# A change to a kernel

A Trainium2 kernel in raw Bass. Each change is traced through the code before it is run; then its result is given, and at the end why.

## The inputs

From the reference program:

~~~python
kernel_name = 'mk_gnn_ffn_d2_gnn_r16_1f936d'
~~~

The reference program's inputs, by name, type and shape:

~~~text
x: float32 [625, 512]
src: int32 [20000]
dst: int32 [20000]
L0_gnn_W_conv: float32 [512, 128]
L0_gnn_b_conv: float32 [128]
L0_gnn_W_lin: float32 [128, 512]
L0_gnn_b_lin: float32 [512]
L0_ffn_Wa: float32 [3, 160, 160]
L0_ffn_ba: float32 [3, 160]
L0_ffn_Ws: float32 [3, 160, 160]
L0_ffn_bs: float32 [3, 160]
L1_gnn_W: float32 [3, 512, 512]
L1_gnn_b: float32 [3, 512]
L1_ffn_Wr: float32 [15, 512]
L1_ffn_br: float32 [15]
L1_ffn_W1: float32 [16, 512, 2048]
L1_ffn_b1: float32 [16, 2048]
L1_ffn_W2: float32 [16, 2048, 512]
L1_ffn_b2: float32 [16, 512]
~~~

## The kernel

This version passes the check below. Parts that the changes do not touch are left out, as marked.

~~~python
from contextlib import ExitStack
import numpy as np
import concourse.bass as bass
from concourse import mybir
F32 = mybir.dt.float32
BF16 = mybir.dt.bfloat16
F16 = mybir.dt.float16
I32 = mybir.dt.int32
U32 = mybir.dt.uint32
ALU = mybir.AluOpType
ACT = mybir.ActivationFunctionType
AX = mybir.AxisListType
N_NODES, DIM, N_EDGES = 625, 512, 20000
NCH = 5
NC = N_NODES // NCH
KD = DIM // 128
HALF = (N_NODES + 1) // 2
NPAD = 2 * HALF
HALVES = ((0, HALF), (HALF, N_NODES))
EPS = 1e-5
RING = 4
GROUP = RING * NC
EG = N_EDGES // GROUP
LAST = NC + 2
SW = NPAD + 2
DW = NC + 1
ACT_D = 2
GE = 160
GM, GT = 128, GE - 128
CASES = 4
NT = CASES + 1
NF = 5
RESULT = 100
NE, HID = 16, 2048
MH = HID // 128
SA, SB_ = 64, 32
ROWS = SA + SB_
FIXED = 2
MORE = (N_NODES - 1) // SA
MAX_PAIRS = NE // 2 + -(-MORE // 2)
TAB = 2 * MAX_PAIRS
ROUND = 12582912.0
EMPTY = 8192.0
def build(nc, x, src, dst, Wconv, bconv, Wlin, blin, Wa, ba, Ws, bs, Wg, bg, Wr, br, W1, b1, W2, b2, out):
    ctx = ExitStack()
    with ctx:
        ctx.enter_context(nc.allow_non_contiguous_dma(reason="small bias columns"))
        def sb(name, shape, dt=F32):
            return ctx.enter_context(nc.sbuf_tensor(name, shape, dt))
        def sem(name):
            return ctx.enter_context(nc.semaphore(name))
        w1_sb = [sb(f"w1_{b}", [128, KD, HID]) for b in range(2)]
        w2_sb = [sb(f"w2_{b}", [128, MH, DIM]) for b in range(2)]
        xs = sb("xs", [128, NCH, DIM])
        xn = sb("xn", [128, NCH, DIM])
        XT = sb("XT", [128, 4 * NPAD])
        H = sb("H", [128, NCH * DIM])
        FB = sb("FB", [128, 4 * NPAD])
        C = sb("C", [128, NCH, NPAD])
        G = sb("G", [128, KD * DIM])
# ... lines 61 to 86 left out
        tab = small[0:1, 684:684 + TAB + 2].bitcast(I32)
        offs = small[:, 518:518 + (TAB + 2) * NCH].rearrange("p (t c) -> p t c", c=NCH)
        P = ctx.enter_context(nc.psum_tensor("P", [128, 8, 512], F32))
        x_dram = nc.dram_tensor("normed_rows", [N_NODES, DIM], F32, kind="Internal").ap()
        sqd = H[:, 1512:1512 + ACT_D * DW // 2].bitcast(BF16).rearrange("p (r n) -> p r n", r=ACT_D)
        S = H[:, 0:RING * SW // 2].bitcast(BF16).rearrange("p (r n) -> p r n", r=RING)
        D = H[:, RING * SW // 2:RING * (SW + DW) // 2].bitcast(BF16).rearrange("p (r n) -> p r n", r=RING)
# ... lines 94 to 115 left out
        def ffn_features(layer, t):
            if t < CASES:
                return (FB if layer else XT)[:, t * N_NODES:(t + 1) * N_NODES]
            return H[:, layer * N_NODES:(layer + 1) * N_NODES]
        def ffn_group(g):
            layer, h, t = g // (2 * NT), g // NT % 2, g % NT
            return (layer, t) + HALVES[h]
# ... lines 123 to 125 left out
        wr_nat = XT[0:15, 1280:1280 + DIM]
        h_sb = H[:, 0:3 * DIM].rearrange("p (t n) -> p t n", t=3)
        xT = [H[:, 1536 + b * KD * SA:1536 + (b + 1) * KD * SA].rearrange("p (k s) -> p k s", k=KD) for b in range(2)]
        xTB = H[:, 2048:2048 + KD * SB_].rearrange("p (k s) -> p k s", k=KD)
        hT = FB[:, 0:MH * SA].rearrange("p (m s) -> p m s", m=MH)
        hTB = FB[:, MH * SA:MH * ROWS].rearrange("p (m s) -> p m s", m=MH)
        y_sb = [XT[:, 1024 + b * 256:1280 + b * 256] for b in range(2)]
        y_sbB = XT[:, 384:512]
        sel = XT[:, 1792:1792 + NCH * SA].rearrange("p (c s) -> p c s", c=NCH)
        x_row = XT[:, 0:256]
        x_rowB = XT[0:2 * SB_, 512:768]
        in_tile = C[:, :, :].rearrange("p c n -> p (c n)")[:, 0:(TAB + 2) * NCH].rearrange("p (t c) -> p t c", c=NCH)
        tok_tile = C[:, :, :].rearrange("p c n -> p (c n)")[:, 160:160 + (TAB + 2) * NCH].rearrange("p (t c) -> p t c", c=NCH)
        slots = C[:, :, :].rearrange("p c n -> p (c n)")[:, 320:320 + NCH * SA].rearrange("p (c s) -> p c s", c=NCH)
        slotsB = C[:, :, :].rearrange("p c n -> p (c n)")[:, 640:640 + NCH * SB_].rearrange("p (c s) -> p c s", c=NCH)
        rows_f = C[:, :, :].rearrange("p c n -> p (c n)")[:, 960:960 + 3 * (TAB + 2)].rearrange("p (a t) -> p a t", a=3)
        rows_i = C[:, :, :].rearrange("p c n -> p (c n)")[:, 1060:1060 + 3 * (TAB + 2)].bitcast(I32).rearrange("p (a t) -> p a t", a=3)
        row_in, row_inB, row_outB, *row_out = (C[:, :, :].rearrange("p c n -> p (c n)")[:, 920 + i:921 + i].bitcast(I32) for i in range(5))
        row_inB = row_inB[0:2 * SB_, :]
        half_ofB = C[:, :, :].rearrange("p c n -> p (c n)")[:, 940:941]
        spos = C[:, :, :].rearrange("p c n -> p (c n)")[:, 930:930 + NCH]
        b1_nat = G[0:2 * NE, 0:HID // 2]
        b1T = G[:, 1536:1536 + NE * (MH + 1)].rearrange("p (e m) -> p e m", e=NE)
        b1T_flat = G[:, 1536:1536 + NE * (MH + 1)]
        bT = [G[:, 1824 + b * (MH + 1):1824 + (b + 1) * (MH + 1)] for b in range(2)]
        b2_rows = G[:, 1024:1024 + DIM]
        part, half_of, quarter_of, part_t = (small[:, 756 + i:757 + i] for i in range(4))
        token = small[:, 721:721 + NCH]
        def sv(at, *dims):
            n = int(np.prod(dims))
            v = small[:, at:at + n]
            names = " ".join(f"d{i}" for i in range(len(dims)))
            if len(dims) > 1:
                v = v.rearrange(f"p ({names}) -> p {names}", **{f"d{i}": d for i, d in enumerate(dims)})
            return v
        leaf = sv(150, NCH, NE)
        keys = sv(716, NCH)
        oh16 = small[:, 230:230 + NCH * NE // 2].bitcast(BF16).rearrange("p (c e) -> p c e", e=NE)
        s_edges, s_x, s_wconv, s_blin, s_cols = (sem(n) for n in ("edges_in", "x_in", "wconv_in", "blin_in", "cols_in"))
        s_wlin, s_ffnw, s_win, s_gw, s_bg2 = (sem(n) for n in ("wlin_in", "ffnw_in", "win_in", "gnnw_in", "bg2_in"))
        s_w1 = [sem(f"w1_in{b}") for b in range(2)]
        s_w2 = [[sem(f"w2_in{b}_{h}") for h in range(2)] for b in range(2)]
        s_iota, s_ident, s_rev, s_ones, s_loops, s_winz = (sem(n) for n in
            ("iota_ready", "ident_ready", "rev_ready", "ones_ready", "loops_ready", "win_cleared"))
        s_pool = sem("pool_chain")
        s_wz = sem("ffn_weights_cleared")
        s_dve = sem("dve_chain")
        s_var, s_std, s_ln = sem("var_ready"), sem("std_ready"), sem("layernorm_ready")
        s_tp, s_tpc = sem("transposed"), sem("transposed_copied")
        s_h0, s_h0c = sem("h0_ready"), sem("h0_copied")
# ... lines 176 to 188 left out
        s_gh, s_ghc, s_ga, s_gac, s_x3 = (sem(n) for n in ("gnn_h", "gnn_h_copied", "gnn_agg", "gnn_agg_copied", "x3_ready"))
        s_lg, s_oh, s_rank, s_table = (sem(n) for n in ("logits", "onehot16", "ranks", "table_ready"))
        s_wrz, s_fold, s_lgT, s_lgc = (sem(n) for n in ("router_cleared", "fold_ready", "logits_by_feature", "logits_copied"))
        s_b2, s_b1, s_b1T, s_b1Tc = (sem(n) for n in
            ("b2_in", "b1_in", "b1_transposed", "b1_copied"))
        s_b2z, s_xst, s_ost, s_slots, s_rows, s_idx = (sem(n) for n in
            ("b2_cleared", "normed_stored", "x3_stored", "slots_ready", "slot_rows", "row_numbers"))
# ... lines 196 to 199 left out
        s_xrow, s_xrowc = sem("tile0_rows"), sem("tile0_rows_copied")
        s_xT, s_xTc = sem("tile_transposed"), sem("tile_copied")
        s_h, s_hc, s_hT, s_gelu, s_l2 = (sem(n) for n in ("hidden_bank", "hidden_copied", "hidden_transposed", "gelu_done", "expert_out"))
        s_bTc, s_ycp, s_w1u = sem("tile_bias_copied"), sem("y_copied"), sem("w1_rows_used")
        s_xTB, s_xTBc, s_hB, s_hBc, s_hTB, s_geluB, s_l2B = (sem(n) for n in ("more_transposed",
            "more_copied", "more_hidden", "more_hidden_copied", "more_hidden_transposed", "more_gelu", "more_out"))
        block = ctx.enter_context(nc.Block())
        ALL_CHUNKS = ((0, NCH),)
        LAST_CHUNKS = ((0, 3), (3, 4), (4, 5))
        def rows16(n):
            return ((0, n // 16 * 16), (n // 16 * 16, n))
        n_ffnw = [0]
        @block.sync
        def _(sp):
# ... lines 214 to 216 left out
            for a, b in rows16(NC):
                sp.dma_start(xs[a:b, :, :], xv[a:b]).then_inc(s_x, 16)
            sp.dma_start(wconv, Wconv.rearrange("(k p) n -> p k n", p=128)).then_inc(s_wconv, 16)
            sp.wait_ge(s_wz, 1)
# ... lines 221 to 245 left out
                for s in range(2):
                    for f0, i0 in ((0, 0), (2, 35)):
                        for f in range(2):
                            r = 2 * (f0 + f) + s
                            sp.dma_start(win[r:r + 1, 2 * q + s, :], w[0, :, i0 + f:i0 + f + 1].rearrange("o a -> a o")).then_inc(s_win, 16)
                    sp.dma_start(win[8 + s:9 + s, 2 * q + s, :], b[0:1, :]).then_inc(s_win, 16)
            for b in range(2):
                for j in range(2):
                    sp.dma_start(w1_sb[b][:, 2 * j:2 * j + 2, :],
                                 W1[b, j * 256:(j + 1) * 256, :].rearrange("(p r) n -> p r n", r=2)).then_inc(s_w1[b], 16)
                for h in range(2):
                    sp.dma_start(w2_sb[b][:, 8 * h:8 * h + 8, :],
                                 W2[b, h * HID // 2:(h + 1) * HID // 2, :].rearrange("(p m) n -> p m n", p=128)).then_inc(s_w2[b][h], 16)
            sp.wait_ge(s_blk, NCH)
            sp.dma_start(blin_b[0:NC, :], blin.rearrange("(a n) -> a n", a=1).to_broadcast([NC, DIM])).then_inc(s_blin, 16)
            sp.wait_ge(s_h0, 2)
            sp.dma_start(wlin, Wlin).then_inc(s_wlin, 16)
            sp.wait_ge(s_y3, 3)
            for l in range(3):
                if l:
                    sp.wait_ge(s_gh, NCH * l)
                sp.dma_start(Gw, Wg[l].rearrange("(k p) n -> p k n", p=128)).then_inc(s_gw, 16)
                if l == 0:
                    sp.dma_start(bg2_b[0:NC, :], bg[2:3, :].to_broadcast([NC, DIM])).then_inc(s_bg2, 16)
            sp.wait_ge(s_gh, NCH * 3)
            sp.dma_start(b1_nat, b1.rearrange("e (h n) -> (e h) n", h=2)).then_inc(s_b1, 16)
            sp.wait_ge(s_b2z, 1)
            sp.dma_start(b2_rows[0:NE, :], b2).then_inc(s_b2, 16)
            for c in range(NCH):
                sp.wait_ge(s_x3, c + 1)
                for a, b in rows16(NC):
                    sp.dma_start(out[c * NC + a:c * NC + b, :], xs[a:b, c, :]).then_inc(s_ost, 16)
                sp.wait_ge(s_ln, 3 * NCH + c + 1)
                for a, b in rows16(NC):
                    sp.dma_start(x_dram[c * NC + a:c * NC + b, :], xn[a:b, c, :]).then_inc(s_xst, 16)
            sp.wait_ge(s_table, 1)
            last = sp.value_load(npairs_t[0:1, 0:1], min_val=NE // 2 - 1, max_val=MAX_PAIRS - 1)
            with sp.Fori(0, last) as p:
                for b in range(2):
                    done = 2 * p + b + 1
                    e = sp.value_load(tab[0:1, bass.ds(done + 1, 1)], min_val=0, max_val=NE - 1)
                    for j in range(2):
                        if j == 0:
                            sp.wait_ge(s_w1u, (done - 1) * (KD - 1) + 2)
                        else:
                            sp.wait_ge(s_h, done * 2)
                        sp.dma_start(w1_sb[b][:, 2 * j:2 * j + 2, :],
                                     W1[bass.ds(e, 1), j * 256:(j + 1) * 256, :].rearrange("a (p r) n -> p (a r) n", r=2)).then_inc(s_w1[b], 16)
                    for h in range(2):
                        sp.wait_ge(s_l2, 4 * (done - 1) + 2 * h + 2)
                        sp.dma_start(w2_sb[b][:, 8 * h:8 * h + 8, :],
                                     W2[bass.ds(e, 1), h * HID // 2:(h + 1) * HID // 2, :].rearrange("a (p m) n -> p (a m) n", p=128)).then_inc(s_w2[b][h], 16)
        @block.gpsimd
        def _(pool):
            n = [0]
            def link(ins):
                n[0] += 1
                ins.then_inc(s_pool, 1)
                pool.wait_ge(s_pool, n[0])
            nc.gpsimd.iota(iota_i[:, :], pattern=[[1, NPAD]], base=0, channel_multiplier=0).then_inc(s_iota, 1)
            nc.gpsimd.iota(part_i, pattern=[[0, 1]], base=0, channel_multiplier=1)
            nc.gpsimd.iota(rev_i, pattern=[[0, NCH * 4], [-1, 16]], base=16, channel_multiplier=0).then_inc(s_rev, 1)
# ... lines 308 to 315 left out
            nc.gpsimd.affine_select(out=tri16[:, :], in_=ones16[:, :], compare_op=ALU.is_gt, fill=0.0, base=0,
                                    pattern=[[1, 128]], channel_multiplier=-1).then_inc(s_ones, 1)
            nc.gpsimd.memset(S[:, :, NPAD:SW], 1.0).then_inc(s_ones, 1)
            link(nc.gpsimd.memset(loops[:, :], 0.0))
            nc.gpsimd.affine_select(out=ident16, in_=ident16, compare_op=ALU.not_equal, fill=1.0, base=0,
# ... lines 321 to 324 left out
            pool.wait_ge(s_fTc, 1)
            nc.gpsimd.tensor_tensor(xs[0:NC, :, :], xs[0:NC, :, :], xn[0:NC, :, :], ALU.add).then_inc(s_xsum, 1)
            pool.wait_ge(s_gh, NCH * 3)
            nc.gpsimd.memset(b2_rows, 0.0).then_inc(s_b2z, 1)
            pool.sem_inc(s_yfree, 2)
            pool.wait_ge(s_xst, 16 * 2 * NCH)
            pool.wait_ge(s_table, 1)
            last = pool.value_load(npairs_t[0:1, 0:1], min_val=NE // 2 - 1, max_val=MAX_PAIRS - 1)
            pool.wait_ge(s_idx, 3)
            def hold(sem, value):
                pool.wait_ge(sem, value)
                pool.sem_inc(s_held, 1)
            def pick(to, which, i, count):
                nc.gpsimd.tensor_copy(to, rows_i[0:to.shape[0], which, bass.ds(i, 1)]).then_inc(s_rin, 1)
                hold(s_rin, count)
            def gather(i, count):
                pick(row_in, 0, i, count)
                nc.gpsimd.indirect_dma_start(out=x_row, out_offset=None, in_=x_dram.rearrange("t (g n) -> (t g) n", g=2),
                                             in_offset=bass.IndirectOffsetOnAxis(ap=row_in, axis=0),
                                             bounds_check=2 * N_NODES - 1, oob_is_err=False).then_inc(s_xr, 16)
            def scatter(i, b, count):
                pick(row_out[b], 0, i, count)
                nc.gpsimd.indirect_dma_start(out=out.rearrange("t (g n) -> (t g) n", g=2),
                                             out_offset=bass.IndirectOffsetOnAxis(ap=row_out[b], axis=0), in_=y_sb[b], in_offset=None,
                                             bounds_check=2 * N_NODES - 1, oob_is_err=False, compute_op=ALU.add).then_inc(s_yst[b], 16)
            pool.wait_ge(s_xT, 1)
            gather(1, 1)
            pick(row_inB, 2, 2 * last, 2)
            pool.wait_ge(s_rowB, 1)
            nc.gpsimd.indirect_dma_start(out=x_rowB, out_offset=None, in_=x_dram.rearrange("t (g n) -> (t g) n", g=2),
                                         in_offset=bass.IndirectOffsetOnAxis(ap=row_inB, axis=0),
                                         bounds_check=2 * N_NODES - 1, oob_is_err=False).then_inc(s_xrB, 16)
            pool.wait_ge(s_ost, 16 * 2 * NCH)
            with pool.Fori(0, last) as p:
                for b in range(2):
                    i = 2 * p + b
                    hold(s_xT, i + 2)
                    gather(i + 2, 2 * i + 3)
                    hold(s_ycp, i + 2)
                    scatter(i, b, 2 * i + 4)
                    hold(s_yst[b], 16 * p + 16)
                    pool.sem_inc(s_yfree, 1)
            hold(s_ycp, 2 * last + 2)
            scatter(2 * last, 0, 4 * last + 3)
            pick(row_outB, 1, 2 * last, 4 * last + 4)
            pool.wait_ge(s_ycpB, 1)
            nc.gpsimd.indirect_dma_start(out=out.rearrange("t (g n) -> (t g) n", g=4),
                                         out_offset=bass.IndirectOffsetOnAxis(ap=row_outB, axis=0), in_=y_sbB, in_offset=None,
                                         bounds_check=4 * N_NODES - 1, oob_is_err=False, compute_op=ALU.add).then_inc(s_ystB, 16)
            hold(s_ycp, 2 * last + 3)
            scatter(2 * last + 1, 1, 4 * last + 5)
            for b in range(2):
                hold(s_yst[b], 16 * last + 16)
            pool.wait_ge(s_ystB, 16)
        @block.scalar
        def _(act):
            batch_no = [0]
            def sqrt_var(batches=ALL_CHUNKS):
                for first, end in batches:
                    batch_no[0] += 1
                    act.wait_ge(s_var, batch_no[0])
                    nc.scalar.activation(rstd[0:NC, first:end], rstd[0:NC, first:end], ACT.Sqrt).then_inc(s_std, 1)
            tp_no = [0]
            def copy_chunk(c, bank):
                tp_no[0] += 1
                act.wait_ge(s_tp, tp_no[0])
                nc.scalar.activation(XTn[:, :, c * NC:(c + 1) * NC], P[:, bank, 0:KD * NC].rearrange("p (k n) -> p k n", k=KD),
                                     ACT.Copy).then_inc(s_tpc, 1)
            def copy_transposed(bank=0):
                for c in range(NCH):
                    copy_chunk(c, bank + c)
# ... lines 396 to 416 left out
            def into_c(t):
                b0, cols = 2 * (t % 3), slice(t * NC, (t + 1) * NC)
                act.wait_ge(s_turned, t + 1)
                nc.scalar.activation(C[0:NC, 0:4, cols], P[0:NC, b0, 0:4 * NC].rearrange("p (m n) -> p m n", m=4), ACT.Copy)
                nc.scalar.activation(C[0:NC, 4, cols], P[0:NC, b0 + 1, 0:NC], ACT.Copy).then_inc(s_A, 1)
# ... lines 422 to 454 left out
            for g in range(1, 4 * NT, 2):
                layer, t, a, b = ffn_group(g)
                act.wait_ge(s_fm, g + 1)
                nc.scalar.activation(ffn_features(layer, t)[:, a:b], P[:, g % 8, 0:b - a], ACT.Relu,
                                     bias=(bf_c[:, t:t + 1] if layer else 0.0)).then_inc(s_fa, 1)
            act.wait_ge(s_y3, 2)
            nc.scalar.activation(y3T[:, HALF:N_NODES], P[0:2 * CASES, 5, 0:N_NODES - HALF], ACT.Identity, bias=b3_c[:, 0:1]).then_inc(s_y3c, 1)
            sqrt_var()
            copy_transposed()
            for l in range(2):
                for g in range(2 * KD):
                    m, (a, b) = g // 2, HALVES[g % 2]
                    act.wait_ge(s_ga, l * (2 * KD) + g + 1)
                    nc.scalar.activation(XTn[:, m, a:b], P[:, (5 + g) % 8, 0:b - a], ACT.Relu,
                                         bias=bg_c[:, l, m:m + 1]).then_inc(s_gac, 1)
# ... lines 470 to 480 left out
            def tile_out(p, b, end=False):
# ... lines 482 to 484 left out
                for rd in range(2):
                    act.wait_ge(s_hT, 2 * i + rd + 1)
                    for j in range(8):
                        m, c = 8 * rd + j, 2 * (j % 4) + j // 4
# ... lines 489 to 498 left out
                act.wait_ge(s_yfree, i + 1)
                act.wait_ge(s_l2, 4 * i + 4)
                nc.scalar.activation(y_sb[b], P[:, 7, 0:256], ACT.Copy).then_inc(s_ycp, 1)
                if more:
                    act.wait_ge(s_l2B, 1)
# ... lines 504 to 510 left out
        def _(pe):
            def keep_warm(n, data, bank=7):
                for _ in range(n):
                    nc.tensor.matmul(P[:, bank, 0:DIM], ident[0:NC, :], data, start=True, stop=True)
# ... lines 515 to 550 left out
            def turn_block(t):
                pe.wait_ge(s_ct, t + 1)
                for m in range(NCH):
                    tr = nc.tensor.transpose(P[0:NC, 2 * (t % 3) + m // 4, (m % 4) * NC:(m % 4 + 1) * NC],
                                             ct[t % 2][:, m * NC:(m + 1) * NC], ident[0:NC, 0:NC])
                tr.then_inc(s_turned, 1)
            def transpose_chunk(c, bank):
                for k in range(KD):
                    t = nc.tensor.transpose(P[:, bank, k * NC:(k + 1) * NC], xn[0:NC, c, k * 128:(k + 1) * 128], ident[0:NC, 0:NC])
                t.then_inc(s_tp, 1)
            def conv_chunk(c, bank, at):
                pe.wait_ge(s_tpc, c + 1)
                for k in range(KD):
                    mm = nc.tensor.matmul(P[0:NC, bank, at:at + 128], XTn[:, k, c * NC:(c + 1) * NC],
                                          wconv[:, k, :], start=(k == 0), stop=(k == KD - 1))
                if c >= 3:
                    mm.then_inc(s_h0, 1)
# ... lines 568 to 594 left out
            def transpose_norm(bank=0):
                ln_no[0] += 1
                for c in range(NCH):
                    pe.wait_ge(s_ln, (ln_no[0] - 1) * NCH + c + 1)
                    transpose_chunk(c, bank + c)
# ... lines 600 to 620 left out
            for g in range(4 * NT):
# ... lines 622 to 624 left out
                if layer and t == 0:
                    done = g - 2 * NT + NT
                    pe.wait_ge(s_fd, (done + 1) // 2)
                    pe.wait_ge(s_fa, done // 2)
                bank = P[:, g % 8, 0:b - a]
                if layer == 0:
# ... lines 631 to 642 left out
            for h, (a, b) in enumerate(HALVES):
                done = 2 * NT + (h + 1) * NT
                pe.wait_ge(s_fd, (done + 1) // 2)
                pe.wait_ge(s_fa, done // 2)
                for t in range(NT):
                    mm = nc.tensor.matmul(P[0:2 * CASES, 4 + h, 0:b - a], w3_T[:, t, :], ffn_features(1, t)[:, a:b],
# ... lines 649 to 658 left out
            def gnn_h(l, first=False):
                pe.wait_ge(s_gw, 16 * (l + 1))
                for c in range(NCH):
                    if first:
                        pe.wait_ge(s_tpc, NCH + c + 1)
                    for k in range(KD):
                        if not first and c == 0 and k in (0, KD - 1):
                            pe.wait_ge(s_gac, l * (2 * KD) - (2 if k == 0 else 0))
                        mm = nc.tensor.matmul(P[0:NC, c, :], XTn[:, k, c * NC:(c + 1) * NC], Gw[:, k, :], start=(k == 0), stop=(k == KD - 1))
                    mm.then_inc(s_gh, 1)
            gnn_h(0, first=True)
            with pe.Fori(0, 2) as l:
                for g in range(2 * KD):
                    m, (a, b) = g // 2, HALVES[g % 2]
                    for c in range(NCH):
                        if g == 0:
                            pe.wait_ge(s_ghc, l * NCH + c + 1)
                        mm = nc.tensor.matmul(P[:, (5 + g) % 8, 0:b - a], Hn[0:NC, c, m * 128:(m + 1) * 128], C[0:NC, c, a:b],
                                              start=(c == 0), stop=(c == NCH - 1))
                    mm.then_inc(s_ga, 1)
                gnn_h(l + 1)
            for t in range(NCH):
                for c in range(NCH):
                    if t == 0:
                        pe.wait_ge(s_ghc, 2 * NCH + c + 1)
                    mm = nc.tensor.matmul(P[0:NC, (5 + t) % 8, :], C[0:NC, c, t * NC:(t + 1) * NC], Hn[0:NC, c, :],
                                          start=(c == 0), stop=(c == NCH - 1))
                mm.then_inc(s_ga, 1)
            def logits(bank, a, b):
                for k in range(KD):
                    mm = nc.tensor.matmul(P[32 * k:32 * (k + 1), bank, 0:b - a], wr_T[:, k, :], XTn[:, k, a:b], start=True, stop=True)
                mm.then_inc(s_lgT, 1)
            def logit_rows(c):
                return nc.tensor.matmul(P[0:NC, 1, c * 16:(c + 1) * 16], lgT[:, c * NC:(c + 1) * NC], fold, start=True, stop=True)
# ... lines 693 to 714 left out
            mm.then_inc(s_rank, 1)
            pe.wait_ge(s_b1, 16)
            for r in range(8):
                t = nc.tensor.transpose(P[:, 5, r * 2 * NE:(r + 1) * 2 * NE], b1_nat.rearrange("p (n r) -> p r n", r=8)[:, r, :], ident[0:2 * NE, 0:2 * NE])
            t.then_inc(s_b1T, 1)
            def turn_rows(i):
                for j in range(2):
                    t = nc.tensor.transpose(P[:, 6, 256 + j * 128:256 + (j + 1) * 128], x_row.rearrange("p (n r) -> p r n", r=2)[:, j, :], ident[:, :])
                t.then_inc(s_xT, 1)
            keep_warm(4, xn[0:NC, 0, :], bank=4)
            pe.wait_ge(s_sel, 1)
            for c in range(NCH):
                for g in range(2):
                    mm = nc.tensor.matmul(P[g * SA:(g + 1) * SA, 6, 0:256], sel[0:NC, c, :], xn[0:NC, c, g * 256:(g + 1) * 256],
                                          start=(c == 0), stop=(c == NCH - 1))
            mm.then_inc(s_xrow, 1)
            pe.wait_ge(s_xrowc, 1)
            turn_rows(0)
            pe.wait_ge(s_slots, 1)
            for which, n, at in ((0, SA, slots), (1, SB_, slotsB), (2, SB_, slotsB)):
                for c in range(NCH):
                    for g in range(2 if which == 2 else 128 // n):
                        mm = nc.tensor.matmul(P[g * n:(g + 1) * n, 7, which * 32:which * 32 + TAB + 2], at[0:NC, c, :],
                                              tok_tile[0:NC, :, c], start=(c == 0), stop=(c == NCH - 1), skip_group_check=True)
            mm.then_inc(s_rows, 1)
            pe.wait_ge(s_table, 1)
            last = pe.value_load(npairs_t[0:1, 0:1], min_val=NE // 2 - 1, max_val=MAX_PAIRS - 1)
            pe.wait_ge(s_b2z, 1)
            pe.wait_ge(s_b2, 16)
            def tile(p, b, end=False):
                i = 2 * p + b
                more = end and b == 0
                pe.wait_ge(s_xTc, i + 1)
                pe.wait_ge(s_w1[b], 32 * (p + 1))
                w1a = w1_sb[b][:, :, :].rearrange("p k (h n g r) -> p k h g n r", h=2, g=2, r=4)
                def first_a(h, k):
                    for g in range(2):
                        mm = nc.tensor.matmul(P[g * SA:(g + 1) * SA, h, :], xT[b][:, k, :], w1a[:, k, h, g],
                                              start=(k == 0), stop=(k == KD - 1))
                    if k == KD - 1:
                        mm.then_inc(s_h, 1)
                    elif h == 1:
                        mm.then_inc(s_w1u, 1)
                def first_b(k):
                    for g in range(4):
                        mm = nc.tensor.matmul(P[g * SB_:(g + 1) * SB_, 2, :], xTB[:, k, :], w1a[:, k, g // 2, g % 2],
                                              start=(k == 0), stop=(k == KD - 1))
                    if k == KD - 1:
                        mm.then_inc(s_hB, 1)
                def turn(to, h):
                    for j in range(4):
                        t = nc.tensor.transpose(P[:, to, j * 128:(j + 1) * 128], h_sb[:, h, j * 128:(j + 1) * 128], ident[:, :])
                    return t
                for k in range(KD):
                    first_a(0, k)
                if more:
                    pe.wait_ge(s_xTBc, 1)
                for k in range(KD):
                    first_a(1, k)
                    if more:
                        first_b(k)
                    if k == 0:
                        pe.wait_ge(s_hc, 2 * i + 1)
                        turn(3, 0).then_inc(s_hT, 1)
                pe.wait_ge(s_bTc, i + 1)
                pe.wait_ge(s_ycp, i + 1)
                for g in range(2):
                    nc.tensor.matmul(P[g * SA:(g + 1) * SA, 7, 0:256], bT[b][:, MH:MH + 1].to_broadcast([128, SA]),
                                     b2_rows[:, g * 256:(g + 1) * 256], start=True, stop=False)
                if not (end and b):
                    pe.wait_ge(s_xr, 16 * i + 16)
                    turn_rows(i + 1)
                pe.wait_ge(s_hc, 2 * i + 2)
                turn(4, 1).then_inc(s_hT, 1)
                def second_a(q):
                    if q % 2 == 0:
                        pe.wait_ge(s_w2[b][q // 2], 16 * (p + 1))
                    pe.wait_ge(s_gelu, 4 * i + q + 1)
                    for m in range(4 * q, 4 * q + 4):
                        for g in range(2):
                            mm = nc.tensor.matmul(P[g * SA:(g + 1) * SA, 7, 0:256], hT[:, m, :], w2_sb[b][:, m, g * 256:(g + 1) * 256],
                                                  start=False, stop=(m == MH - 1))
                    mm.then_inc(s_l2, 1)
                def second_b(q):
                    pe.wait_ge(s_geluB, q + 1)
                    if q == 0:
                        for g in range(4):
                            nc.tensor.matmul(P[g * SB_:(g + 1) * SB_, 5, 0:128], bT[b][:, MH:MH + 1].to_broadcast([128, SB_]),
                                             b2_rows[:, g * 128:(g + 1) * 128], start=True, stop=False)
                    for m in range(4 * q, 4 * q + 4):
                        for g in range(4):
                            mm = nc.tensor.matmul(P[g * SB_:(g + 1) * SB_, 5, 0:128], hTB[:, m, :], w2_sb[b][:, m, g * 128:(g + 1) * 128],
                                                  start=False, stop=(m == MH - 1))
                    return mm
                second_a(0)
                if more:
                    pe.wait_ge(s_hBc, 1)
                    turn(0, 2).then_inc(s_hTB, 1)
                for q in range(1, 4):
                    second_a(q)
                if more:
                    for q in range(4):
                        mm = second_b(q)
                    mm.then_inc(s_l2B, 1)
            with pe.Fori(0, last) as p:
                for b in range(2):
                    tile(p, b)
            pe.wait_ge(s_xrB, 16)
            pe.wait_ge(s_hc, 4 * last)
            pe.sem_inc(s_peh, 1)
            for r in range(2):
                t = nc.tensor.transpose(P[:, 1, r * 2 * SB_:(r + 1) * 2 * SB_], x_rowB.rearrange("p (n r) -> p r n", r=2)[:, r, :],
                                        ident[0:2 * SB_, 0:2 * SB_])
            t.then_inc(s_xTB, 1)
            for b in range(2):
                tile(last, b, end=True)
        @block.vector
        def _(dve):
            n = [0]
            def link(ins):
                n[0] += 1
                ins.then_inc(s_dve, 1)
                dve.wait_ge(s_dve, n[0])
# ... lines 838 to 878 left out
            def onehots(t):
                lo_g = dve.value_load(ranges[0:1, 0, t:t + 1], min_val=0, max_val=EG - 1)
                length = dve.value_load(ranges[0:1, 1, t:t + 1], min_val=1, max_val=EG)
                base = dve.value_load(ranges[0:1, 2, t:t + 1], min_val=0, max_val=NCH * EG)
                even = t * NC - t % 2
                with dve.Fori(0, length) as u:
                    for j in range(RING):
                        dve.wait_ge(s_used, (base + u) * RING + j + 1)
                        hot = ts(S[0:NC, j, 0:NPAD], iota[0:NC, :], ef[0:NC, 0, j, bass.ds(lo_g + u, 1)], None, ALU.is_equal)
                        if j >= ACT_D:
                            hot = ts(D[0:NC, j, :], iota[0:NC, even:even + DW], ef[0:NC, 1, j, bass.ds(lo_g + u, 1)], None, ALU.is_equal)
                        hot.then_inc(s_onehot, 1)
            def invert(t):
                dve.wait_ge(s_sq, t + 1)
                nc.vector.reciprocal(dis_c[0:NC, t:t + 1], dis_c[0:NC, t:t + 1]).then_inc(s_disc, 1)
            batch_no = [0]
            def norm(chunk_ready=None, batches=ALL_CHUNKS):
                for first, end in batches:
# ... lines 897 to 908 left out
                    for c in range(first, end):
                        ts(xn[0:NC, c, :], xs[0:NC, c, :], mv[0:NC, c, 0:1], rstd[0:NC, c:c + 1], ALU.subtract, ALU.mult).then_inc(s_ln, 1)
            onehots(0)
            dve.wait_ge(s_x, 32)
# ... lines 913 to 928 left out
            def x1_chunk(c):
                dve.wait_ge(s_lin, c + 1)
                tt(xs[0:NC, c, :], xs[0:NC, c, :], P[0:NC, c, :], ALU.add).then_inc(s_x1, 1)
                dve.wait_ge(s_x1, c + 1)
            norm(x1_chunk)
# ... lines 934 to 995 left out
            def x3_chunk(c):
                dve.wait_ge(s_ga, 4 * KD + c + 1)
                link(tt(xn[0:NC, c, :], P[0:NC, (5 + c) % 8, :], bg2_b[0:NC, :], ALU.add))
                stt(xs[0:NC, c, :], xn[0:NC, c, :], 0.0, xs[0:NC, c, :], ALU.max, ALU.add).then_inc(s_x3, 1)
                dve.wait_ge(s_x3, c + 1)
            norm(x3_chunk, LAST_CHUNKS)
# ... lines 1002 to 1020 left out
            nc.vector.tensor_copy(oh16[0:NC], leaf[0:NC]).then_inc(s_oh, 1)
            nc.vector.memset(x_rowB, 0.0).then_inc(s_rowB, 1)
            cnt16, top, big, cap, jump, extra = (sv(230 + 16 * i, NE) for i in (3, 4, 5, 6, 7, 8))
            cmp, val, le = sv(374, NE, MORE), sv(518, NCH, NE), keys
# ... lines 1025 to 1050 left out
            tt(sel[0:NC], iota[0:NC, 0:SA].unsqueeze(1).to_broadcast([NC, NCH, SA]),
               le[0:NC, :].unsqueeze(2).to_broadcast([NC, NCH, SA]), ALU.is_equal).then_inc(s_sel, 1)
            link(ts(more[:, 0:5], iota[:, 0:5], 2.0, cnt16[:, NE - 1:NE], ALU.mult, ALU.is_lt))
            link(nc.vector.tensor_reduce(more[:, 5:6], more[:, 0:5], AX.X, ALU.add))
# ... lines 1055 to 1073 left out
            link(stt(eidf, one, tmp[:, 2:3], eid, ALU.mult, ALU.add))
            nc.vector.tensor_copy(tab[0:1, :], eidf[0:1, :]).then_inc(s_table, 1)
            link(ts(row, pos, float(NE), float(SB_), ALU.min, ALU.mult))
            link(stt(one, pos, float(SA), row, ALU.mult, ALU.add))
# ... lines 1078 to 1080 left out
            nc.vector.tensor_copy(b1T[:, :, 0:MH].rearrange("p e (q r) -> p e q r", r=8),
                                  P[:, 5, 0:256].rearrange("p (r e q) -> p e q r", r=8, q=2))
            nc.vector.tensor_copy(b1T[:, :, MH], ident[:, 0:NE]).then_inc(s_b1Tc, 1)
            def copy_inputs(i, b):
                dve.wait_ge(s_xT, i + 1)
                nc.vector.tensor_copy(xT[b].rearrange("p (g j) s -> p j g s", g=2),
                                      P[:, 6, 256:512].rearrange("p (j g s) -> p j g s", j=2, g=2)).then_inc(s_xTc, 1)
            dve.wait_ge(s_table, 1)
            dve.wait_ge(s_xrow, 1)
            nc.vector.tensor_copy(x_row, P[:, 6, 0:256]).then_inc(s_xrowc, 1)
            copy_inputs(0, 0)
# ... lines 1092 to 1102 left out
            tt(slotsB[0:NC], iota[0:NC, SA:ROWS].unsqueeze(1).to_broadcast([NC, NCH, SB_]),
               spos[0:NC, :].unsqueeze(2).to_broadcast([NC, NCH, SB_]), ALU.is_equal).then_inc(s_slots, 1)
            link(ts(half_ofB, part, float(SB_), -2.0, ALU.is_ge, ALU.add))
            dve.wait_ge(s_rows, 1)
            for which, per, of in ((0, 2.0, half_of), (1, 4.0, quarter_of), (2, 2.0, half_ofB)):
# ... lines 1108 to 1110 left out
                link(stt(rows_f[0:rows, which, :], v, per, rows_f[0:rows, which, :], ALU.mult, ALU.add))
                ts(rows_i[0:rows, which, :], rows_f[0:rows, which, :], of[0:rows, :], None, ALU.add).then_inc(s_idx, 1)
            dve.wait_ge(s_b1Tc, 1)
            last = dve.value_load(npairs_t[0:1, 0:1], min_val=NE // 2 - 1, max_val=MAX_PAIRS - 1)
            def tile_copies(p, b, end=False):
                i = 2 * p + b
                e = dve.value_load(tab[0:1, bass.ds(i, 1)], min_val=0, max_val=NE - 1)
                for t in range(2):
                    dve.wait_ge(s_h, 2 * i + t + 1)
                    nc.vector.tensor_copy(h_sb[:, t, :].rearrange("p (r n) -> p r n", r=4), P[:, t, :].rearrange("p (n r) -> p r n", r=4)).then_inc(s_hc, 1)
                    if t == 0:
                        nc.vector.tensor_copy(bT[b], b1T_flat[:, bass.ds(e * (MH + 1), MH + 1)]).then_inc(s_bTc, 1)
                if end and b == 0:
                    dve.wait_ge(s_hB, 1)
                    nc.vector.tensor_copy(h_sb[:, 2, :].rearrange("p (r n) -> p r n", r=4), P[:, 2, :].rearrange("p (n r) -> p r n", r=4)).then_inc(s_hBc, 1)
                if not (end and b):
                    copy_inputs(i + 1, 1 - b)
            with dve.Fori(0, last) as p:
                for b in range(2):
                    tile_copies(p, b)
            dve.wait_ge(s_xTB, 1)
            nc.vector.tensor_copy(xTB.rearrange("p (g r) s -> p r g s", g=2),
                                  P[:, 1, 0:KD * SB_].rearrange("p (r g s) -> p r g s", r=2, g=2)).then_inc(s_xTBc, 1)
            for b in range(2):
                tile_copies(last, b, end=True)
_INS = ["x", "src", "dst", "L0_gnn_W_conv", "L0_gnn_b_conv", "L0_gnn_W_lin", "L0_gnn_b_lin", "L0_ffn_Wa", "L0_ffn_ba",
        "L0_ffn_Ws", "L0_ffn_bs", "L1_gnn_W", "L1_gnn_b", "L1_ffn_Wr", "L1_ffn_br", "L1_ffn_W1", "L1_ffn_b1",
        "L1_ffn_W2", "L1_ffn_b2"]
def kernel(**inputs):
    import numpy as _np
    import concourse.bacc as _bacc
    from concourse import mybir as _mybir
    from concourse.bass_utils import run_bass_kernel_spmd as _run
    nc = _bacc.Bacc("TRN2", target_bir_lowering=False, num_devices=1)
    arrays, args = {}, []
    for name in _INS:
        a = _np.ascontiguousarray(inputs[name])
        arrays[f"in_{name}"] = a
        args.append(nc.dram_tensor(f"in_{name}", a.shape, _mybir.dt.from_np(a.dtype), kind="ExternalInput").ap())
    args.append(nc.dram_tensor("out_0", (N_NODES, DIM), _mybir.dt.float32, kind="ExternalOutput").ap())
# ... lines 1151 to 1154 left out
~~~

## The check

Each version is built for the chip and then run in the instruction-level simulator with its race detector on. The run must end, and the outputs must be finite and agree with the reference within bounds. A version can fail by a data race, a semaphore race, a deadlock, NaN or inf, wrong values, a read of memory that it has not written, or a refusal by the build. The simulator fills memory that was never written with NaN and refuses most reads of bytes that still belong to an earlier tile.

## Change 1, to the kernel above

~~~diff
--- before.py
+++ after.py
@@ -35,7 +35,7 @@
 MH = HID // 128
 SA, SB_ = 64, 32
 ROWS = SA + SB_
-FIXED = 2
+FIXED = 3
 MORE = (N_NODES - 1) // SA
 MAX_PAIRS = NE // 2 + -(-MORE // 2)
 TAB = 2 * MAX_PAIRS
@@ -134,21 +134,22 @@
         sel = XT[:, 1792:1792 + NCH * SA].rearrange("p (c s) -> p c s", c=NCH)
         x_row = XT[:, 0:256]
         x_rowB = XT[0:2 * SB_, 512:768]
-        in_tile = C[:, :, :].rearrange("p c n -> p (c n)")[:, 0:(TAB + 2) * NCH].rearrange("p (t c) -> p t c", c=NCH)
-        tok_tile = C[:, :, :].rearrange("p c n -> p (c n)")[:, 160:160 + (TAB + 2) * NCH].rearrange("p (t c) -> p t c", c=NCH)
-        slots = C[:, :, :].rearrange("p c n -> p (c n)")[:, 320:320 + NCH * SA].rearrange("p (c s) -> p c s", c=NCH)
-        slotsB = C[:, :, :].rearrange("p c n -> p (c n)")[:, 640:640 + NCH * SB_].rearrange("p (c s) -> p c s", c=NCH)
-        rows_f = C[:, :, :].rearrange("p c n -> p (c n)")[:, 960:960 + 3 * (TAB + 2)].rearrange("p (a t) -> p a t", a=3)
-        rows_i = C[:, :, :].rearrange("p c n -> p (c n)")[:, 1060:1060 + 3 * (TAB + 2)].bitcast(I32).rearrange("p (a t) -> p a t", a=3)
-        row_in, row_inB, row_outB, *row_out = (C[:, :, :].rearrange("p c n -> p (c n)")[:, 920 + i:921 + i].bitcast(I32) for i in range(5))
+        maps = C[:, :, :].rearrange("p c n -> p (c n)")[:, HID:NCH * NPAD]
+        in_tile, tok_tile = (maps[:, i * 140:i * 140 + (TAB + 2) * NCH].rearrange("p (t c) -> p t c", c=NCH) for i in range(2))
+        slots = maps[:, 280:280 + NCH * SA].rearrange("p (c s) -> p c s", c=NCH)
+        slotsB = maps[:, 600:600 + NCH * SB_].rearrange("p (c s) -> p c s", c=NCH)
+        rows_f = maps[:, 760:760 + 3 * (TAB + 2)].rearrange("p (a t) -> p a t", a=3)
+        rows_i = maps[:, 850:850 + 3 * (TAB + 2)].bitcast(I32).rearrange("p (a t) -> p a t", a=3)
+        row_in, row_inB, row_outB, *row_out = (maps[:, 940 + i:941 + i].bitcast(I32) for i in range(5))
         row_inB = row_inB[0:2 * SB_, :]
-        half_ofB = C[:, :, :].rearrange("p c n -> p (c n)")[:, 940:941]
-        spos = C[:, :, :].rearrange("p c n -> p (c n)")[:, 930:930 + NCH]
-        b1_nat = G[0:2 * NE, 0:HID // 2]
-        b1T = G[:, 1536:1536 + NE * (MH + 1)].rearrange("p (e m) -> p e m", e=NE)
-        b1T_flat = G[:, 1536:1536 + NE * (MH + 1)]
-        bT = [G[:, 1824 + b * (MH + 1):1824 + (b + 1) * (MH + 1)] for b in range(2)]
-        b2_rows = G[:, 1024:1024 + DIM]
+        half_ofB = maps[:, 950:951]
+        spos = maps[:, 955:955 + NCH]
+        b1_nat = H[0:2 * NE, 0:HID // 2]
+        b1T = FB[:, 1536:1536 + NE * (MH + 1)].rearrange("p (e m) -> p e m", e=NE)
+        b1T_flat = FB[:, 1536:1536 + NE * (MH + 1)]
+        bT = [FB[:, 1824 + b * (MH + 1):1824 + (b + 1) * (MH + 1)] for b in range(2)]
+        w1_two = [G[:, 0:HID]] + [a[:, :, :].rearrange("p c n -> p (c n)")[:, 0:HID] for a in (C, xs, xn)]
+        b2_rows = FB[:, 1900:1900 + DIM]
         part, half_of, quarter_of, part_t = (small[:, 756 + i:757 + i] for i in range(4))
         token = small[:, 721:721 + NCH]
         def sv(at, *dims):
@@ -163,7 +164,8 @@
         oh16 = small[:, 230:230 + NCH * NE // 2].bitcast(BF16).rearrange("p (c e) -> p c e", e=NE)
         s_edges, s_x, s_wconv, s_blin, s_cols = (sem(n) for n in ("edges_in", "x_in", "wconv_in", "blin_in", "cols_in"))
         s_wlin, s_ffnw, s_win, s_gw, s_bg2 = (sem(n) for n in ("wlin_in", "ffnw_in", "win_in", "gnnw_in", "bg2_in"))
-        s_w1 = [sem(f"w1_in{b}") for b in range(2)]
+        s_w1 = [[sem(f"w1_in{b}_{j}") for j in range(2)] for b in range(2)]
+        s_w1_two = sem("w1_in_tile2")
         s_w2 = [[sem(f"w2_in{b}_{h}") for h in range(2)] for b in range(2)]
         s_iota, s_ident, s_rev, s_ones, s_loops, s_winz = (sem(n) for n in
             ("iota_ready", "ident_ready", "rev_ready", "ones_ready", "loops_ready", "win_cleared"))
@@ -252,7 +254,7 @@
             for b in range(2):
                 for j in range(2):
                     sp.dma_start(w1_sb[b][:, 2 * j:2 * j + 2, :],
-                                 W1[b, j * 256:(j + 1) * 256, :].rearrange("(p r) n -> p r n", r=2)).then_inc(s_w1[b], 16)
+                                 W1[b, j * 256:(j + 1) * 256, :].rearrange("(p r) n -> p r n", r=2)).then_inc(s_w1[b][j], 16)
                 for h in range(2):
                     sp.dma_start(w2_sb[b][:, 8 * h:8 * h + 8, :],
                                  W2[b, h * HID // 2:(h + 1) * HID // 2, :].rearrange("(p m) n -> p m n", p=128)).then_inc(s_w2[b][h], 16)
@@ -268,7 +270,10 @@
                 if l == 0:
                     sp.dma_start(bg2_b[0:NC, :], bg[2:3, :].to_broadcast([NC, DIM])).then_inc(s_bg2, 16)
             sp.wait_ge(s_gh, NCH * 3)
-            sp.dma_start(b1_nat, b1.rearrange("e (h n) -> (e h) n", h=2)).then_inc(s_b1, 16)
+            def first_of_two(k):
+                j, r = k // 2, k % 2
+                sp.dma_start(w1_two[k], W1[2, j * 256:(j + 1) * 256, :].rearrange("(p r) n -> p r n", r=2)[:, r, :]).then_inc(s_w1_two, 16)
+            first_of_two(0)
             sp.wait_ge(s_b2z, 1)
             sp.dma_start(b2_rows[0:NE, :], b2).then_inc(s_b2, 16)
             for c in range(NCH):
@@ -278,23 +283,42 @@
                 sp.wait_ge(s_ln, 3 * NCH + c + 1)
                 for a, b in rows16(NC):
                     sp.dma_start(x_dram[c * NC + a:c * NC + b, :], xn[a:b, c, :]).then_inc(s_xst, 16)
+            sp.wait_ge(s_ga, 4 * KD + NCH)
+            sp.dma_start(b1_nat, b1.rearrange("e (h n) -> (e h) n", h=2)).then_inc(s_b1, 16)
+            first_of_two(1)
+            sp.wait_ge(s_ost, 16 * 2 * NCH)
+            first_of_two(2)
+            sp.wait_ge(s_xst, 16 * 2 * NCH)
+            sp.wait_ge(s_xrow, 1)
+            first_of_two(3)
             sp.wait_ge(s_table, 1)
             last = sp.value_load(npairs_t[0:1, 0:1], min_val=NE // 2 - 1, max_val=MAX_PAIRS - 1)
-            with sp.Fori(0, last) as p:
+            def load_w1(i, b, user):
+                e = sp.value_load(tab[0:1, bass.ds(i, 1)], min_val=0, max_val=NE - 1)
+                for j in range(2):
+                    if j == 0:
+                        sp.wait_ge(s_w1u, user + 1)
+                    else:
+                        sp.wait_ge(s_h, 2 * user + 2)
+                    sp.dma_start(w1_sb[b][:, 2 * j:2 * j + 2, :],
+                                 W1[bass.ds(e, 1), j * 256:(j + 1) * 256, :].rearrange("a (p r) n -> p (a r) n", r=2)).then_inc(s_w1[b][j], 16)
+            def load_w2(i, b):
+                e = sp.value_load(tab[0:1, bass.ds(i, 1)], min_val=0, max_val=NE - 1)
+                for h in range(2):
+                    sp.wait_ge(s_l2, 4 * (i - 2) + 2 * h + 2)
+                    sp.dma_start(w2_sb[b][:, 8 * h:8 * h + 8, :],
+                                 W2[bass.ds(e, 1), h * HID // 2:(h + 1) * HID // 2, :].rearrange("a (p m) n -> p (a m) n", p=128)).then_inc(s_w2[b][h], 16)
+            load_w1(4, 0, user=0)
+            load_w2(2, 0)
+            load_w1(3, 1, user=1)
+            load_w2(3, 1)
+            load_w2(4, 0)
+            load_w1(5, 1, user=3)
+            load_w2(5, 1)
+            with sp.Fori(2, last) as p:
                 for b in range(2):
-                    done = 2 * p + b + 1
-                    e = sp.value_load(tab[0:1, bass.ds(done + 1, 1)], min_val=0, max_val=NE - 1)
-                    for j in range(2):
-                        if j == 0:
-                            sp.wait_ge(s_w1u, (done - 1) * (KD - 1) + 2)
-                        else:
-                            sp.wait_ge(s_h, done * 2)
-                        sp.dma_start(w1_sb[b][:, 2 * j:2 * j + 2, :],
-                                     W1[bass.ds(e, 1), j * 256:(j + 1) * 256, :].rearrange("a (p r) n -> p (a r) n", r=2)).then_inc(s_w1[b], 16)
-                    for h in range(2):
-                        sp.wait_ge(s_l2, 4 * (done - 1) + 2 * h + 2)
-                        sp.dma_start(w2_sb[b][:, 8 * h:8 * h + 8, :],
-                                     W2[bass.ds(e, 1), h * HID // 2:(h + 1) * HID // 2, :].rearrange("a (p m) n -> p (a m) n", p=128)).then_inc(s_w2[b][h], 16)
+                    load_w1(2 * p + b + 2, b, user=2 * p + b)
+                    load_w2(2 * p + b + 2, b)
         @block.gpsimd
         def _(pool):
             n = [0]
@@ -344,6 +368,7 @@
                                              bounds_check=2 * N_NODES - 1, oob_is_err=False).then_inc(s_xr, 16)
             def scatter(i, b, count):
                 pick(row_out[b], 0, i, count)
+                hold(s_ycp, i + 2)
                 nc.gpsimd.indirect_dma_start(out=out.rearrange("t (g n) -> (t g) n", g=2),
                                              out_offset=bass.IndirectOffsetOnAxis(ap=row_out[b], axis=0), in_=y_sb[b], in_offset=None,
                                              bounds_check=2 * N_NODES - 1, oob_is_err=False, compute_op=ALU.add).then_inc(s_yst[b], 16)
@@ -360,18 +385,15 @@
                     i = 2 * p + b
                     hold(s_xT, i + 2)
                     gather(i + 2, 2 * i + 3)
-                    hold(s_ycp, i + 2)
                     scatter(i, b, 2 * i + 4)
                     hold(s_yst[b], 16 * p + 16)
                     pool.sem_inc(s_yfree, 1)
-            hold(s_ycp, 2 * last + 2)
             scatter(2 * last, 0, 4 * last + 3)
             pick(row_outB, 1, 2 * last, 4 * last + 4)
             pool.wait_ge(s_ycpB, 1)
             nc.gpsimd.indirect_dma_start(out=out.rearrange("t (g n) -> (t g) n", g=4),
                                          out_offset=bass.IndirectOffsetOnAxis(ap=row_outB, axis=0), in_=y_sbB, in_offset=None,
                                          bounds_check=4 * N_NODES - 1, oob_is_err=False, compute_op=ALU.add).then_inc(s_ystB, 16)
-            hold(s_ycp, 2 * last + 3)
             scatter(2 * last + 1, 1, 4 * last + 5)
             for b in range(2):
                 hold(s_yst[b], 16 * last + 16)
@@ -745,19 +767,27 @@
                 i = 2 * p + b
                 more = end and b == 0
                 pe.wait_ge(s_xTc, i + 1)
-                pe.wait_ge(s_w1[b], 32 * (p + 1))
-                w1a = w1_sb[b][:, :, :].rearrange("p k (h n g r) -> p k h g n r", h=2, g=2, r=4)
+                usual = not isinstance(p, int) or p != 1 or b == 1
+                blocks = [w1_sb[b][:, k, :] for k in range(KD)] if usual else w1_two
+                w1a = [w.rearrange("p (h n g r) -> p h g n r", h=2, g=2, r=4) for w in blocks]
+                def first_ready(j):
+                    if not usual:
+                        pe.wait_ge(s_w1_two, 16 * KD)
+                    elif b or isinstance(p, int):
+                        pe.wait_ge(s_w1[b][j], 16 * (p + 1))
+                    else:
+                        pe.wait_ge(s_w1[b][j], 16 * p)
                 def first_a(h, k):
                     for g in range(2):
-                        mm = nc.tensor.matmul(P[g * SA:(g + 1) * SA, h, :], xT[b][:, k, :], w1a[:, k, h, g],
+                        mm = nc.tensor.matmul(P[g * SA:(g + 1) * SA, h, :], xT[b][:, k, :], w1a[k][:, h, g],
                                               start=(k == 0), stop=(k == KD - 1))
                     if k == KD - 1:
                         mm.then_inc(s_h, 1)
-                    elif h == 1:
+                    elif h == 1 and k == 1:
                         mm.then_inc(s_w1u, 1)
                 def first_b(k):
                     for g in range(4):
-                        mm = nc.tensor.matmul(P[g * SB_:(g + 1) * SB_, 2, :], xTB[:, k, :], w1a[:, k, g // 2, g % 2],
+                        mm = nc.tensor.matmul(P[g * SB_:(g + 1) * SB_, 2, :], xTB[:, k, :], w1a[k][:, g // 2, g % 2],
                                               start=(k == 0), stop=(k == KD - 1))
                     if k == KD - 1:
                         mm.then_inc(s_hB, 1)
@@ -765,17 +795,17 @@
                     for j in range(4):
                         t = nc.tensor.transpose(P[:, to, j * 128:(j + 1) * 128], h_sb[:, h, j * 128:(j + 1) * 128], ident[:, :])
                     return t
-                for k in range(KD):
-                    first_a(0, k)
+                for j in range(2):
+                    first_ready(j)
+                    for h in range(2):
+                        for k in (2 * j, 2 * j + 1):
+                            first_a(h, k)
                 if more:
                     pe.wait_ge(s_xTBc, 1)
-                for k in range(KD):
-                    first_a(1, k)
-                    if more:
+                    for k in range(KD):
                         first_b(k)
-                    if k == 0:
-                        pe.wait_ge(s_hc, 2 * i + 1)
-                        turn(3, 0).then_inc(s_hT, 1)
+                pe.wait_ge(s_hc, 2 * i + 1)
+                turn(3, 0).then_inc(s_hT, 1)
                 pe.wait_ge(s_bTc, i + 1)
                 pe.wait_ge(s_ycp, i + 1)
                 for g in range(2):
@@ -816,7 +846,10 @@
                     for q in range(4):
                         mm = second_b(q)
                     mm.then_inc(s_l2B, 1)
-            with pe.Fori(0, last) as p:
+            for p in range(2):
+                for b in range(2):
+                    tile(p, b)
+            with pe.Fori(2, last) as p:
                 for b in range(2):
                     tile(p, b)
             pe.wait_ge(s_xrB, 16)
~~~

### Trace

1. The diff, hunk by hunk.
   - `FIXED` 2→3.
   - The scratch maps move into `maps` = C columns 2048..3130. `b1_nat` moves to H. `b1T`, `bT` and `b2_rows` move to FB. `w1_two` is new, over G, C, xs and xn.
   - `s_w1` becomes `[b][j]`, and `s_w1_two` is new.
   - SP: four `first_of_two` loads, `b1_nat` loaded later, `load_w1`/`load_w2` with unrolled loads and `Fori(2, last)`.
   - Pool: `hold(s_ycp, i + 2)` moves inside `scatter`.
   - PE `tile`: weights are chosen per tile and waits are per j. `s_w1u` rises once per tile. Layer one is ordered j, h, k. `pe.wait_ge(s_xTBc, 1)` and `first_b` come after all of `first_a`. `turn(3, 0)` comes after layer one.
   - PE: tiles 0..3 are unrolled, then `Fori(2, last)`.

2. Do the new maps fit? MORE = 624//64 = 9, MAX_PAIRS = 8+5 = 13, TAB = 26, so (TAB+2)*5 = 140. The ranges are 0..140, 140..280, slots 280..600, slotsB 600..760, rows_f 760..844, rows_i 850..934, rows 940..945, half 950 and spos 955..960. The view holds 3130-2048 = 1082 columns. They are disjoint, and none meets C[0:2048].

3. FB has 4*626 = 2504 columns. hT takes 0..1024, hTB 1024..1536, b1T 1536..1808, bT 1824..1858 and b2_rows 1900..2412. These are disjoint. Pool's memset of `b2_rows` waits for `s_gh` 15. The printed FB readers, the FFN matmuls, come earlier on PE. Aliases in left-out lines cannot be judged.

4. Are the `w1_two` targets free?
   - G: the load follows `sp.wait_ge(s_gh, NCH * 3)`, the last Gw read.
   - C and H: `s_ga` ≥ 4*4+5 = 21 is reached after 16 increments in the two loop trips and 5 at the end, so the last reads of C and Hn are complete.
   - xs: SP has passed every `s_x3` and `s_ln` wait, then waits for `s_ost` 160.
   - xn: `s_xst` 160 and `s_xrow` 1. The chunk transposes, `keep_warm` and the sel matmuls precede or carry that increment.
   
   All four loads are covered. H[0:1024] as `b1_nat` meets `h_sb` only after tile 0's `s_h`, which PE raises after the b1 transposes.

5. Weight counts. `s_w1[0][j]` gets 16 from tile 0, 32 from tile 4 and 48 from tile 6. The waits are 16 at p=0 and `16 * p` = 32 at p=2, 48 at p=3. For b=1, tiles 1, 3, 5 give 16, 32, 48 against `16 * (p + 1)`. At the tail, `last` is a register value and not an int, so b=0 waits 16*last and b=1 waits 16*(last+1). Loads end at tile 2*last+1, so both are reached. `s_w1_two` has 4 DMAs and one wait for 64, its full total. The counts agree.

6. Reuse. `s_w1u` rises once per tile at h=1, k=1, after all four (h, k<2) groups, and `load_w1` waits for user+1. Half j=1 waits for `s_h` ≥ 2*user+2, the tile's last k. Users are 0, 1, 3, then 2p+b. `load_w2(2,0)` waits for `s_l2` 2 and 4, `load_w2(4,0)` for 10 and 12, and p=2 (tile 6) for 18 and 20. The old expert is always consumed.

7. Can SP and PE wait on each other? SP's order is w1(4), w2(2), w1(3), w2(3), w2(4), w1(5), w2(5). Tile 2 needs `w1_two` and w2(2), and w2(4) waits for tile 2. Tile 3 needs w1(3) and w2(3), both issued before. There is no cycle. The table's use of FIXED is in left-out lines.

8. Pool: each tile still performs the same number of holds, and the `s_ycp` values are 2*last+2 and 2*last+3 as before. `row_out[b]` is rewritten only after `hold(s_yst[b], 16 * p + 16)`.

9. PE banks in ordinary tiles. Bank 0 of tile i was copied out before `s_hc` 2i-1, and bank 1 before `s_hc` 2i, both waited for in tile i-1. Bank 3 now takes `turn(3, 0)` later, after `s_gelu` of the previous tile. Ordinary tiles close.

10. What of the last pair, where bank 1 has another tenant? Before it, PE does:
   `t = nc.tensor.transpose(P[:, 1, r * 2 * SB_:...], x_rowB...)` and `t.then_inc(s_xTB, 1)`.
   DVE answers with `dve.wait_ge(s_xTB, 1)`, then `tensor_copy(xTB..., P[:, 1, 0:KD * SB_]...)` with `s_xTBc`. It reads columns 0..128 of bank 1.
   Previously PE ran `first_a(0, k)` in bank 0, waited for `s_xTBc`, and only then ran `first_a(1, k)`, which writes bank 1. Now the tile with `more` runs `for j: first_ready(j); for h in range(2): ... first_a(h, k)` before `pe.wait_ge(s_xTBc, 1)`. `first_a(1, 0)` writes `P[g * SA:(g + 1) * SA, 1, :]` with start=True, all 512 columns of bank 1 on all 128 partitions.

11. Does another wait order it? With i = 2*last, PE first waits for `s_xTc` ≥ 2*last+1. That increment comes from `copy_inputs(2*last, 0)`, at the end of `tile_copies(last-1, 1)`, ahead of DVE's wait on `s_xTB`, so it does not cover the copy. `first_ready(j)` waits for `s_w1[0][j]` ≥ 16*last; those loads depend on `s_w1u` and `s_h` of tile 2*last-2, not on this copy. `s_hc` ≥ 4*last was taken before the transposes. Four matmuls in bank 0 come in between, but they are mere time, not an order. Nothing closes the pair.

12. The pair is therefore a TensorE write against a VectorE read of the same bytes in one PSUM bank. The Trainium skill's PSUM page says the hardware does not arbitrate this and that two engines on one bank and quadrant must be kept apart by a semaphore. Even a copy that finished early in simulated time would remain unordered for the race detector. Overwritten columns would also spoil `xTB`, but that is a consequence. The tail runs for every `last` ≥ 7.

13. Weighing. Layout, counts, weight reuse and the SP/PE order close on the printed lines. The missing order on bank 1 between `first_a(1, 0)` of tile 2*last and DVE's `xTB` copy does not depend on data and is met first. The forecast is a data race on PSUM bank 1.

Verdict before the run: it fails with a data race (chance of passing: 4 in 100).

### Result

The version failed with a data race.

~~~text
PsumBankConflict: PSUM bank conflict (core 0): DVE READ(P) and the earlier PE WRITE(P) both use PSUM bank 1, partitions 0-31, and nothing orders them: the earlier instruction is PE instruction #1682 and engine DVE is only synchronized with PE instructions through #1675.
Prior Instruction I-2741 :  PE Matmult out=[dt.float32@P_set+512:[[4096, 64], [1, 512]]] in=[dt.float32@w1_0_set+3072:[[8192, 128], [8, 128], [1, 4]], dt.float32@H_set+1600:[[2560, 128], [1, 64]]] start_tensor_calc=False stop_tensor_calc=False tile_size=(128, 64) tile_position=(0, 0) 
Current Instruction I-4047 : DVE TensorCopy wait:S[more_transposed]>=1 out=[dt.float32@H_set+2048:[[2560, 128], [32, 2], [64, 2], [1, 32]]] in=[dt.float32@P_set+512:[[4096, 128], [1, 128]]]  update:S[more_copied]++1
~~~

## Trying a fix

Steps 10 to 12 found it. The PE write at `P_set+512`, weights `w1_0_set+3072` (k=1, h=1), is `first_a(1, 1)`, a sibling of step 10's `first_a(1, 0)`. DVE, synchronized only through #1675, reads bank 1. PE needs `s_xTBc` before any bank 1 write.

~~~diff
--- before.py
+++ after.py
@@ -796,4 +796,6 @@
                         t = nc.tensor.transpose(P[:, to, j * 128:(j + 1) * 128], h_sb[:, h, j * 128:(j + 1) * 128], ident[:, :])
                     return t
+                if more:
+                    pe.wait_ge(s_xTBc, 1)
                 for j in range(2):
                     first_ready(j)
@@ -802,5 +804,4 @@
                             first_a(h, k)
                 if more:
-                    pe.wait_ge(s_xTBc, 1)
                     for k in range(KD):
                         first_b(k)
~~~

With `s_xTBc` awaited before layer one, every bank 1 write of tile 2*last follows DVE's copy, and `first_b` stays covered. No cycle arises: DVE needs only `s_xTB`, raised earlier by PE, and the previous tile's increments. No count changes. The other tiles already order banks 0 and 1 through `s_hc`. The remaining risk is a second fault in the last pair or a wrong value from left-out lines. Chance of passing: 88 in 100.

The patched version passed the check.

The pass confirms that waiting for `s_xTBc` before layer one cures the fault in the simulator; the patched version was not run on a chip. It holds slightly more than needed: the four bank 0 matmuls for k=0 and k=1 need no such wait, so their possible overlap with DVE's copy is given up. The cause's "any bank 1 write" is too wide: the `x_rowB` transposes write bank 1 before that copy. The sentence that the other tiles order banks 0 and 1 through `s_hc` is too wide as well: tile 0 writes these banks before any rise of `s_hc`, and bank 0 of tile 2*last+1 was last used by `turn(0, 2)`, after which PE waits for `s_geluB` in `second_b`. The reads that raise `s_geluB` are in left-out lines.

## Why change 1 failed

Two engines that use one PSUM bank and quadrant need a semaphore order between them; the Trainium skill's PSUM page gives this rule, and the message reports a breach of it on bank 1, partitions 0-31. Before the change, `pe.wait_ge(s_xTBc, 1)` stood between `first_a(0, k)` and `first_a(1, k)` and supplied it. A chip would likely be harmed too (not run): an overlap raises a collision error with wrong data, and a later copy reads hidden sums instead of transposed rows.

The trace in hindsight. The trace's forecast was right. Steps 10 and 11 decided it, and they hold: bank 1 is written ahead of the wait on `s_xTBc`, and no other wait covers DVE's copy. Recounted: `s_xTc` 2*last+1 comes from `copy_inputs(2*last, 0)`, `s_hc` 4*last precedes the transposes, and 2 k times 2 g gives four bank 0 matmuls in between. Step 9's close of bank 3 rests on `tile_out`, whose reads are partly left out, and steps 3 and 7 name left-out lines. Step 5's one wait for 64 is a single line that tile 2 issues twice, once for each j; its value is right. The patched version's pass leaves the layout, weight counts and SP order of steps 2 to 7 untroubled in the simulator.

To carry over. When matmuls are reordered so that a wait moves behind some of them, list each PSUM bank those matmuls write and check whether that wait was the one protecting another engine's pending read or write of the same bank and quadrant; if it was, some order must still take its place, or one of the two accesses must move to another bank or quadrant.
